# Sliding-window mask for the first tile of each step: a ScalarE-prepared copy with its own semaphore, read by the VectorE row-maximum pass

A Trainium2 kernel in raw Bass, reviewed for correctness before it was run.

## The reference

~~~python
import numpy as np
import jax
import jax.numpy as jnp
def _softmax(x, axis=-1):
    return jax.nn.softmax(x, axis=axis)
def _gelu(x):
    return jax.nn.gelu(x, approximate=True)
def _silu(x):
    return jax.nn.silu(x)
def _sigmoid(x):
    return jax.nn.sigmoid(x)
def _layernorm(x, axis=-1, eps=1e-05):
    m = jnp.mean(x, axis=axis, keepdims=True)
    v = jnp.var(x, axis=axis, keepdims=True)
    return (x - m) / jnp.sqrt(v + eps)
def _scatter_add(tgt, idx, src, axis=0):
    return tgt.at[idx].add(src)
def _segment_sum(src, seg, n):
    return jax.ops.segment_sum(src, seg, n)
kernel_name = 'mk_sandwich_d1_jaxref_r8_333c8b'
def setup_inputs(seed: int=0):
    np.random.seed(seed)
    _w = jnp.asarray
    def _L0_attn_setup():
        import jax, jax.numpy as jnp
        import numpy as np
        B, N, HID = (1, 256, 512)
        H, KVH, D, W = (32, 8, 128, 64)
        THETA = 10000.0
        GATE_NORM = 16.0
        def rope(x, pos):
            half = jnp.arange(D // 2, dtype=jnp.float32)
            inv = 1.0 / THETA ** (2.0 * half / D)
            fr = pos[:, None].astype(jnp.float32) * inv[None, :]
            emb = jnp.concatenate([fr, fr], axis=-1)
            cos, sin = (jnp.cos(emb)[None, None], jnp.sin(emb)[None, None])
            x1, x2 = jnp.split(x, 2, axis=-1)
            rot = jnp.concatenate([-x2, x1], axis=-1)
            return x * cos + rot * sin
        def gla_scan(q, k, v, g):
            qt, kt, vt, gt = (jnp.moveaxis(t, 2, 0) for t in (q, k, v, g))
            b, h = (q.shape[0], q.shape[1])
            S0 = jnp.zeros((b, h, D, D), jnp.float32)
            def step(S, x):
                q_t, k_t, v_t, g_t = x
                S = S * jnp.exp(g_t)[..., None] + k_t[..., None] * v_t[..., None, :]
                return (S, jnp.einsum('bhk,bhkv->bhv', q_t, S))
            _, o = jax.lax.scan(step, S0, (qt, kt, vt, gt))
            return jnp.moveaxis(o, 0, 2)
        def sliding_window_attn(q, k, v):
            b, h, n, d = q.shape
            nb = n // W
            qb = q.reshape(b, h, nb, W, d)
            def two_blocks(x):
                xb = x.reshape(b, h, nb, W, d)
                prev = jnp.concatenate([jnp.zeros_like(xb[:, :, :1]), xb[:, :, :-1]], axis=2)
                return jnp.concatenate([prev, xb], axis=3)
            kb, vb = (two_blocks(k), two_blocks(v))
            scores = jnp.einsum('bhnqd,bhnkd->bhnqk', qb, kb) / jnp.sqrt(jnp.float32(d))
            a = jnp.arange(W)[:, None]
            c = jnp.arange(2 * W)[None, :]
            rel = a + W - c
            base = (rel >= 0) & (rel <= W)
            blk = jnp.arange(nb)[:, None, None]
            keypos = (blk - 1) * W + c[None]
            mask = base[None] & (keypos >= 0)
            scores = jnp.where(mask[None, None], scores, -jnp.inf)
            p = jax.nn.softmax(scores, axis=-1)
            ob = jnp.einsum('bhnqk,bhnkd->bhnqd', p, vb)
            return ob.reshape(b, h, n, d)
        key = jax.random.key(seed)
        ks = jax.random.split(key, 5)
        s = 0.02
        return {'hidden_states': jax.random.normal(ks[0], (B, N, HID), jnp.float32), 'Wq': jax.random.normal(ks[1], (HID, H * D), jnp.float32) * s, 'Wk': jax.random.normal(ks[2], (HID, KVH * D), jnp.float32) * s, 'Wv': jax.random.normal(ks[3], (HID, KVH * D), jnp.float32) * s, 'Wo': jax.random.normal(ks[4], (H * D, HID), jnp.float32) * s}
    _L0_attn_in = _L0_attn_setup()
    def _L0_ffn_setup():
        import jax, jax.numpy as jnp
        import numpy as np
        NF4_CODE = jnp.array([-1.0, -0.6961928009986877, -0.5250730514526367, -0.39491748809814453, -0.28444138169288635, -0.18477343022823334, -0.09105003625154495, 0.0, 0.07958029955625534, 0.16093020141124725, 0.24611230194568634, 0.33791524171829224, 0.44070982933044434, 0.5626170039176941, 0.7229568362236023, 1.0], dtype=jnp.float32)
        BLOCKSIZE = 64
        def nf4_quant_dequant(w):
            shape = w.shape
            flat = w.reshape(-1, BLOCKSIZE)
            absmax = jnp.max(jnp.abs(flat), axis=1, keepdims=True)
            normalized = flat / jnp.where(absmax == 0, 1.0, absmax)
            bounds = (NF4_CODE[:-1] + NF4_CODE[1:]) * 0.5
            idx = jnp.searchsorted(bounds, normalized)
            return (NF4_CODE[idx] * absmax).reshape(shape)
        key = jax.random.key(seed)
        k1, k2, k3, kx = jax.random.split(key, 4)
        D, H = (512, 1376)
        scale = 0.02
        w1 = jax.random.normal(k1, (H, D), jnp.float32) * scale
        w2 = jax.random.normal(k2, (H, D), jnp.float32) * scale
        w3 = jax.random.normal(k3, (D, H), jnp.float32) * scale
        x = jax.random.normal(kx, (2, 256, D), jnp.float32)
        return {'x': x, 'w1': w1, 'w2': w2, 'w3': w3}
    _L0_ffn_in = _L0_ffn_setup()
    _d = {'L0_attn_hidden_states': _L0_attn_in['hidden_states'], 'L0_attn_Wq': _L0_attn_in['Wq'], 'L0_attn_Wk': _L0_attn_in['Wk'], 'L0_attn_Wv': _L0_attn_in['Wv'], 'L0_attn_Wo': _L0_attn_in['Wo'], 'L0_ffn_w1': _L0_ffn_in['w1'], 'L0_ffn_w2': _L0_ffn_in['w2'], 'L0_ffn_w3': _L0_ffn_in['w3']}
    _x0 = _d['L0_attn_hidden_states']
    _d['L0_attn_hidden_states'] = jax.random.normal(jax.random.fold_in(jax.random.key(seed), 1), (2, 1024, 512), dtype=_x0.dtype)
    del _x0
    return _d
def reference(L0_attn_hidden_states, L0_attn_Wq, L0_attn_Wk, L0_attn_Wv, L0_attn_Wo, L0_ffn_w1, L0_ffn_w2, L0_ffn_w3):
    def _L0_attn_ref(hidden_states, Wq, Wk, Wv, Wo):
        import jax, jax.numpy as jnp
        import numpy as np
        B, N, HID = (1, 256, 512)
        H, KVH, D, W = (32, 8, 128, 64)
        THETA = 10000.0
        GATE_NORM = 16.0
        def rope(x, pos):
            half = jnp.arange(D // 2, dtype=jnp.float32)
            inv = 1.0 / THETA ** (2.0 * half / D)
            fr = pos[:, None].astype(jnp.float32) * inv[None, :]
            emb = jnp.concatenate([fr, fr], axis=-1)
            cos, sin = (jnp.cos(emb)[None, None], jnp.sin(emb)[None, None])
            x1, x2 = jnp.split(x, 2, axis=-1)
            rot = jnp.concatenate([-x2, x1], axis=-1)
            return x * cos + rot * sin
        def gla_scan(q, k, v, g):
            qt, kt, vt, gt = (jnp.moveaxis(t, 2, 0) for t in (q, k, v, g))
            b, h = (q.shape[0], q.shape[1])
            S0 = jnp.zeros((b, h, D, D), jnp.float32)
            def step(S, x):
                q_t, k_t, v_t, g_t = x
                S = S * jnp.exp(g_t)[..., None] + k_t[..., None] * v_t[..., None, :]
                return (S, jnp.einsum('bhk,bhkv->bhv', q_t, S))
            _, o = jax.lax.scan(step, S0, (qt, kt, vt, gt))
            return jnp.moveaxis(o, 0, 2)
        def sliding_window_attn(q, k, v):
            b, h, n, d = q.shape
            nb = n // W
            qb = q.reshape(b, h, nb, W, d)
            def two_blocks(x):
                xb = x.reshape(b, h, nb, W, d)
                prev = jnp.concatenate([jnp.zeros_like(xb[:, :, :1]), xb[:, :, :-1]], axis=2)
                return jnp.concatenate([prev, xb], axis=3)
            kb, vb = (two_blocks(k), two_blocks(v))
            scores = jnp.einsum('bhnqd,bhnkd->bhnqk', qb, kb) / jnp.sqrt(jnp.float32(d))
            a = jnp.arange(W)[:, None]
            c = jnp.arange(2 * W)[None, :]
            rel = a + W - c
            base = (rel >= 0) & (rel <= W)
            blk = jnp.arange(nb)[:, None, None]
            keypos = (blk - 1) * W + c[None]
            mask = base[None] & (keypos >= 0)
            scores = jnp.where(mask[None, None], scores, -jnp.inf)
            p = jax.nn.softmax(scores, axis=-1)
            ob = jnp.einsum('bhnqk,bhnkd->bhnqd', p, vb)
            return ob.reshape(b, h, n, d)
        b, n, _ = hidden_states.shape
        grp = H // KVH
        q = hidden_states @ Wq
        k = hidden_states @ Wk
        v = hidden_states @ Wv
        g = k
        q = q.reshape(b, n, H, D).transpose(0, 2, 1, 3)
        k = k.reshape(b, n, KVH, D).transpose(0, 2, 1, 3)
        v = v.reshape(b, n, KVH, D).transpose(0, 2, 1, 3)
        g = g.reshape(b, n, KVH, D).transpose(0, 2, 1, 3)
        k = jnp.repeat(k, grp, axis=1)
        v = jnp.repeat(v, grp, axis=1)
        g = jnp.repeat(g, grp, axis=1)
        sq, sk, sv = (q, k, v)
        qs = jax.nn.softmax(q.astype(jnp.float32), axis=-1)
        ks_ = jax.nn.softmax(k.astype(jnp.float32), axis=-1)
        gs = jax.nn.log_sigmoid(g.astype(jnp.float32)) / GATE_NORM
        o_lin = gla_scan(qs, ks_, v.astype(jnp.float32), gs)
        pos = jnp.arange(n)
        sq = rope(sq, pos)
        sk = rope(sk, pos)
        y = sliding_window_attn(sq, sk, sv)
        o_ = 0.5 * y + 0.5 * o_lin
        o_ = o_.astype(jnp.bfloat16).astype(jnp.float32)
        o = o_.transpose(0, 2, 1, 3).reshape(b, n, H * D) @ Wo
        return o
    def _L0_ffn_ref(x, w1, w2, w3):
        import jax, jax.numpy as jnp
        import numpy as np
        NF4_CODE = jnp.array([-1.0, -0.6961928009986877, -0.5250730514526367, -0.39491748809814453, -0.28444138169288635, -0.18477343022823334, -0.09105003625154495, 0.0, 0.07958029955625534, 0.16093020141124725, 0.24611230194568634, 0.33791524171829224, 0.44070982933044434, 0.5626170039176941, 0.7229568362236023, 1.0], dtype=jnp.float32)
        BLOCKSIZE = 64
        def nf4_quant_dequant(w):
            shape = w.shape
            flat = w.reshape(-1, BLOCKSIZE)
            absmax = jnp.max(jnp.abs(flat), axis=1, keepdims=True)
            normalized = flat / jnp.where(absmax == 0, 1.0, absmax)
            bounds = (NF4_CODE[:-1] + NF4_CODE[1:]) * 0.5
            idx = jnp.searchsorted(bounds, normalized)
            return (NF4_CODE[idx] * absmax).reshape(shape)
        dq1 = nf4_quant_dequant(w1)
        dq2 = nf4_quant_dequant(w2)
        dq3 = nf4_quant_dequant(w3)
        gate = jnp.einsum('bsd,hd->bsh', x, dq1)
        up = jnp.einsum('bsd,hd->bsh', x, dq2)
        h = jax.nn.silu(gate) * up
        return jnp.einsum('bsh,dh->bsd', h, dq3)
    x = L0_attn_hidden_states
    x = x + _layernorm(_L0_attn_ref(_layernorm(x, axis=-1), L0_attn_Wq, L0_attn_Wk, L0_attn_Wv, L0_attn_Wo), axis=-1)
    x = x + _layernorm(_L0_ffn_ref(_layernorm(x, axis=-1), L0_ffn_w1, L0_ffn_w2, L0_ffn_w3), axis=-1)
    return x
_drawn_inputs = setup_inputs
def setup_inputs(seed=0):
    import zlib
    import numpy as np
    out = dict(_drawn_inputs(seed))
    spreads = {}
    factors = {}
    for name, (base, spread) in spreads.items():
        noise = np.random.default_rng([zlib.crc32(name.encode()), seed]).standard_normal(out[name].shape)
        drawn = base * np.exp(spread * noise) if base else spread * noise
        out[name] = jnp.asarray(drawn.astype(out[name].dtype))
    for name, factor in factors.items():
        out[name] = (out[name] * factor).astype(out[name].dtype)
    return out
~~~

## The kernel before

This version passed the check below.

Parts that the change does not touch are left out, as marked.

~~~python
from contextlib import ExitStack
import numpy as np
import concourse.bass as bass
from concourse import mybir
F32 = mybir.dt.float32
F16 = mybir.dt.float16
BF16 = mybir.dt.bfloat16
ALU = mybir.AluOpType
ACT = mybir.ActivationFunctionType
AX = mybir.AxisListType
P = 128
HID = 512
NC = HID // P
HEADS, KVH = 32, 8
GRP = HEADS // KVH
BATCH, SEQ, WIN = 2, 1024, 64
TILES = BATCH * SEQ // P
TPB = SEQ // P
STEP = 4
TURNS = KVH * TILES
STEPS = TURNS // STEP
FFN = 1376
FC = (FFN + P - 1) // P
FLAST = FFN - (FC - 1) * P
QW = GRP * P
KVW = 2 * P
WW = QW + KVW + HID
WSCALE = 256.0
HSCALE = 16.0
ATT_SCALE = float(P) ** -0.5
EPS = 1e-5
MASKED = -1e30
BLK = 64
# ... lines 34 to 37 left out
CODE = np.array([-1.0, -0.6961928009986877, -0.5250730514526367, -0.39491748809814453,
# ... lines 39 to 41 left out
BOUND = ((CODE[:-1] + CODE[1:]) * np.float32(0.5)).astype(np.float32)
DELTA = (CODE[1:] - CODE[:-1]).astype(np.float32)
class Tile:
# ... lines 45 to 48 left out
    def back(self, lag):
        q = self.p - lag
        return Tile(self.i + q // STEP, q % STEP) if q // STEP else Tile(self.i, q)
    def count(self):
        return self.i * STEP + (self.p + 1)
# ... lines 54 to 66 left out
def layer(nc, x, wq, wk, wv, wo, wf, cosc, sinc, winmask, causal, cumsum, identc, keepc, dq, out):
# ... lines 68 to 77 left out
    with ExitStack() as whole:
        def sbw(name, shape, dt):
            return whole.enter_context(nc.sbuf_tensor(name, shape, dt))
        def sem(name):
            return whole.enter_context(nc.semaphore(name))
# ... lines 83 to 86 left out
        bank = [whole.enter_context(nc.psum_tensor(f"bank{j}", [P, 512], F32)) for j in range(8)]
# ... lines 88 to 94 left out
def attention(nc, sem, bank, rows, xh, xl, ident, stats, x_rows, wq_v, wk_v, wv_v, wo_v, wf_v, wf_p, dq_v, dq_p,
              cosc, sinc, winmask, causal, cumsum, identc, keepc):
    with ExitStack() as ctx:
        def sb(name, shape, dt=F32):
            return ctx.enter_context(nc.sbuf_tensor(name, shape, dt))
# ... lines 100 to 102 left out
        sin = sb("sin", [P, 2, STEP, 2, P // 2])
        win = sb("win", [P, 2, 512], BF16)
        identb = sb("identb", [P, P], BF16)
        cau = sb("cau", [P, 512], BF16)
# ... lines 107 to 117 left out
        qtT = sb("qtT", [P, 2, 2, GRP, WIN])
        pr = sb("pr", [P, 2, 512])
        pa = sb("pa", [P, 2, 512])
        oT = sb("oT", [P, 2, GRP, 2, WIN], BF16)
        kc = sb("kc", [P, 2, P])
        ks = sb("ks", [P, 2, P])
        kabs = sb("kabs", [P, 2, P])
        gh = sb("gh", [P, 2, P], F16)
        gl = sb("gl", [P, 2, P], F16)
        ke = sb("ke", [P, 2, P])
        edT = sb("edT", [P, 2, 130])
        kt = sb("kt", [P, 2, P])
        ktT = sb("ktT", [P, 2, P])
        krT = sb("krT", [P, 4, WIN])
        va = sb("va", [P, 4, P])
        vm = sb("vm", [P, 4, P])
        sr = sb("sr", [P, 2, P])
        em = sb("em", [P, 2, 1])
        kmx = sb("kmx", [P, 2, 1])
        nkm = sb("nkm", [P, 2, 1])
        ksum = sb("ksum", [P, 2, 1])
        rks = sb("rks", [P, 2, 1])
        qmx = sb("qmx", [P, 2, GRP])
        nqm = sb("nqm", [P, 2, GRP])
        qsum = sb("qsum", [P, 2, GRP])
        rq = sb("rq", [P, 2, GRP])
        pmx = sb("pmx", [P, 2, GRP])
        psm = sb("psm", [P, 2, GRP])
        rp = sb("rp", [P, 2, GRP])
        gate = sb("gate", [P, 1])
        f_raw = sb("f_raw", [P, NF4_PIECE])
        f_abs = sb("f_abs", [P, NF4_PIECE])
        f_nrm = sb("f_nrm", [P, NF4_PIECE])
        f_max = sb("f_max", [P, 2, NF4_PIECE // BLK])
        f_safe = sb("f_safe", [P, NF4_PIECE // BLK])
        f_rec = sb("f_rec", [P, NF4_PIECE // BLK])
        f_s = sb("f_s", [P, 8, NF4_PIECE])
        f_acc = sb("f_acc", [P, NF4_PIECE])
        f_dq = sb("f_dq", [P, NF4_PIECE])
        PQ, PKV, X0, X1, SC, SM, PO, PW = bank
        kneg = PKV[:, 2 * P:3 * P]
        ked = SM[:, 0:P]
        su = SM[:, 0:P]
        names = """q_done kv_done small_done qrT_done at_done sc_done pt_done u_done qsT_done ktT_done o_done
            wo_done v_ev ke_ev e1_ev l1_ev q_exp dec_ev krT_ev qrT_ev p_exp ktT_ev oT_ev
            kmx_d nkm_a kabs_ev kneg_d krope_d g_d gl_d rks_d kt_d qmx_d nqm_a qrope_d rq_d qt_d pmx_d
            rp_d pm_d pa_ev su_d em_d sr_d acc_d qrope_p krope_p qn_p pn_p
            wqk_sc wqk_hi wqk_lo wo_sc wo_hi wo_lo raw_a raw_b consts z_id
            x_st x_mv x_var x_sd x_rs x_shift x_norm x_turned x_hi x_lo zeroed id_in
            f_in f_absd f_maxd f_safed f_recd f_nrmd f_sd f_ad f_dqd f_out f_rin f_rest f_rout""".split()
        s = {n: sem("s_" + n) for n in names}
        part_columns = ((0, 256), (256, 512), (512, 768), (QW + KVW, WW))
        def part_of(job, part):
            lo, hi = part_columns[part]
            src = raw_qkv[:, lo:hi] if part < 3 else raw_o[:]
            kind, n = ("wqk", job * 3 + (part + 1)) if part < 3 else ("wo", job + 1)
            return src, lo, hi, s[kind + "_sc"], s[kind + "_hi"], s[kind + "_lo"], n
        x_in = [sem(f"x_in{g}") for g in range(TILES // STEP)]
        x_bank = bank[0:4]
        acc = rows
        t_index = lambda t: t.i % (TILES // STEP)
        block = ctx.enter_context(nc.Block())
        @block.sync
        def _(sp):
            def load_x(g):
                ts = slice(g * STEP, (g + 1) * STEP)
                sp.dma_start(rows[:, ts, :], x_rows[:, ts, :]).then_inc(x_in[g], 16)
            def load_weights(c, k, job):
                if not (isinstance(job, int) and job == 0):
                    sp.wait_ge(s["wqk_lo"], job * 3)
                sp.dma_start(raw_qkv[:, 0:QW], wq_v[c, k]).then_inc(s["raw_a"], 16)
                sp.dma_start(raw_qkv[:, QW:QW + P], wk_v[c, k]).then_inc(s["raw_a"], 16)
                sp.dma_start(raw_qkv[:, QW + P:], wv_v[c, k]).then_inc(s["raw_a"], 16)
                if not (isinstance(job, int) and job == 0):
                    sp.wait_ge(s["wo_lo"], job)
                sp.dma_start(raw_o[:], wo_v[c, k]).then_inc(s["raw_b"], 16)
            def load_piece(i, n):
                if not (isinstance(i, int) and i == 0):
                    sp.wait_ge(s["f_nrmd"], n)
                sp.dma_start(f_raw[:], wf_p[:, i, :]).then_inc(s["f_in"], 16)
            def store_piece(i):
                sp.wait_ge(s["f_dqd"], i + 1)
                sp.dma_start(dq_p[:, i, :], f_dq[:]).then_inc(s["f_out"], 16)
            sp.dma_start(f_dq[:, 0:NF4_REST], wf_v[:, STEPS * NF4_PIECE:]).then_inc(s["f_rin"], 16)
            load_x(0)
            sp.dma_start(ident[:], identc).then_inc(s["id_in"], 16)
# ... lines 204 to 211 left out
            for job in range(2, NC):
                load_weights(job, 0, job)
            sp.wait_ge(s["f_rest"], 5 + 29 + 1)
            sp.dma_start(dq_v[:, STEPS * NF4_PIECE:], f_dq[:, 0:NF4_REST]).then_inc(s["f_rout"], 16)
            load_piece(0, 0)
            for c in range(NC):
# ... lines 218 to 226 left out
            store_piece(STEPS - 1)
            sp.wait_ge(s["f_out"], 16 * STEPS)
            sp.wait_ge(s["f_rout"], 16)
        @block.gpsimd
        def _(pool):
            nc.gpsimd.memset(vm[:], 0.0).then_inc(s["z_id"], 1)
            def rotate_q(t):
                r = t.p % 2
                wait_tile(pool, s["qrope_d"], t)
                nc.gpsimd.tensor_tensor(qc[:, r, :], qc[:, r, :], qs[:, r, :], ALU.add).then_inc(s["qrope_p"], 1)
            def rotate_k(t):
                r = t.p % 2
                wait_tile(pool, s["krope_d"], t)
                nc.gpsimd.tensor_tensor(kc[:, r, :], kc[:, r, :], ks[:, r, :], ALU.add).then_inc(s["krope_p"], 1)
            def softmax_q(t):
                r = t.p % 2
# ... lines 243 to 256 left out
            def nf4_add(t):
                for k in NF4_STEPS[t.p]:
                    pool.wait_ge(s["f_sd"], t.i * 15 + (k + 1))
                    if k == 1:
                        if not (isinstance(t.i, int) and t.i == 0):
                            pool.wait_ge(s["f_dqd"], t.i)
                        nc.gpsimd.tensor_tensor(f_acc[:], f_s[:, 0, :], f_s[:, 1, :], ALU.add).then_inc(s["f_ad"], 1)
                    elif k > 1:
                        pool.wait_ge(s["f_ad"], t.i * 14 + (k - 1))
                        nc.gpsimd.tensor_tensor(f_acc[:], f_acc[:], f_s[:, k % 8, :], ALU.add).then_inc(s["f_ad"], 1)
            def split_wo(job):
                src, lo, hi, scaled, high, _, n = part_of(job, 3)
# ... lines 269 to 287 left out
                    nf4_add(l1)
                    softmax_p(l1)
                if t.real():
                    split_low(t.i + NC, t.p)
                if isinstance(t.i, int) and t.i == 0:
                    for g in ((0, 1), (2,), (3,), ())[t.p]:
                        clear(g)
            pool.wait_ge(s["x_norm"], TILES)
            turns(pool, 1, turn)
        @block.scalar
        def _(act):
            def k_exps(t):
                r = t.p % 2
                wait_tile(act, s["kv_done"], t)
                wait_tile(act, s["krope_d"], t)
                wait_tile(act, s["o_done"], t, 3)
                nc.scalar.activation(va[:, t.p, :], PKV[:, P:2 * P], ACT.Copy, scale=0.5 / WSCALE)
                nc.scalar.activation(vm[0:WIN, t.p, :], PKV[0:WIN, P:2 * P], ACT.Copy, scale=0.5 / WSCALE)
                nc.scalar.activation(vm[WIN:P, (t.p + 1) % 4, :], PKV[WIN:P, P:2 * P], ACT.Copy, scale=0.5 / WSCALE)\
                    .then_inc(s["v_ev"], 1)
                wait_tile(act, s["kmx_d"], t)
                nc.scalar.activation(nkm[:, r, :], kmx[:, r, :], ACT.Copy, scale=1.0 / WSCALE).then_inc(s["nkm_a"], 1)
                wait_tile(act, s["nkm_a"], t)
                nc.scalar.activation(ke[:, r, :], PKV[:, 0:P], ACT.Exp, bias=nkm[:, r, :], scale=1.0 / WSCALE,
                                     accum_out=ksum[:, r, :]).then_inc(s["ke_ev"], 1)
                nc.scalar.activation(kabs[:, r, :], PKV[:, 0:P], ACT.Abs, scale=1.0 / WSCALE).then_inc(s["kabs_ev"], 1)
                wait_tile(act, s["kabs_ev"], t)
                nc.scalar.activation(kabs[:, r, :], kabs[:, r, :], ACT.Exp, scale=-1.0).then_inc(s["e1_ev"], 1)
                wait_tile(act, s["e1_ev"], t)
                nc.scalar.activation(kabs[:, r, :], kabs[:, r, :], ACT.Ln, bias=1.0).then_inc(s["l1_ev"], 1)
            def q_exps(t):
                r = t.p % 2
                wait_tile(act, s["qmx_d"], t)
                nc.scalar.activation(nqm[:, r, :], qmx[:, r, :], ACT.Copy, scale=1.0 / WSCALE).then_inc(s["nqm_a"], 1)
                wait_tile(act, s["nqm_a"], t)
                wait_tile(act, s["qrope_d"], t)
                wait_tile(act, s["qsT_done"], t, 2)
                for h in range(GRP):
                    last = nc.scalar.activation(qe[:, r, h * P:(h + 1) * P], PQ[:, h * P:(h + 1) * P], ACT.Exp,
                                                bias=nqm[:, r, h:h + 1], scale=1.0 / WSCALE,
                                                accum_out=qsum[:, r, h:h + 1])
                last.then_inc(s["q_exp"], 1)
            def decays(t):
                r = t.p % 2
                wait_tile(act, s["small_done"], t)
                nc.scalar.activation(krT[:, 1 - r, :], SM[:, 260:260 + WIN], ACT.Copy)
                wait_tile(act, s["sc_done"], t, 1)
                nc.scalar.activation(krT[:, 2 + r, :], SM[:, 260 + WIN:260 + P], ACT.Copy).then_inc(s["krT_ev"], 1)
                wait_tile(act, s["qt_d"], t, 2)
                wait_tile(act, s["sr_d"], t, 1)
                nc.scalar.activation(edT[:, r, :], SM[:, P:P + 130], ACT.Exp)
                nc.scalar.activation(ked, ked, ACT.Exp, scale=-1.0).then_inc(s["dec_ev"], 1)
            def copy_qrT(t):
                wait_tile(act, s["qrT_done"], t)
                wait_tile(act, s["sc_done"], t, 2)
                nc.scalar.activation(qrT[:, t.p % 2].rearrange("p b h n -> p h b n"),
                                     X0[:].rearrange("p (h b n) -> p h b n", h=GRP, b=2), ACT.Copy)\
                    .then_inc(s["qrT_ev"], 1)
            def p_exps(t):
                r = t.p % 2
                wait_tile(act, s["pmx_d"], t)
                wait_tile(act, s["pt_done"], t, 2)
                for j in range(GRP):
                    last = nc.scalar.activation(pr[:, r, j * P:(j + 1) * P], SC[:, j * P:(j + 1) * P], ACT.Exp,
                                                bias=pmx[:, r, j:j + 1], scale=-1.0,
                                                accum_out=psm[:, r, j:j + 1])
                last.then_inc(s["p_exp"], 1)
            def copy_pa(t):
                wait_tile(act, s["pt_done"], t)
                wait_tile(act, s["o_done"], t, 2)
                nc.scalar.activation(pa[:, t.p % 2, :], X1[:], ACT.Copy).then_inc(s["pa_ev"], 1)
            def copy_ktT(t):
                wait_tile(act, s["ktT_done"], t)
                nc.scalar.activation(ktT[:, t.p % 2, :], SM[:, 0:P], ACT.Copy).then_inc(s["ktT_ev"], 1)
            def nf4_abs(t):
                i = t.i
                if t.p == 0:
                    act.wait_ge(s["f_in"], i * 16 + 16)
                    if isinstance(i, int) and i == 0:
                        act.wait_ge(s["f_rest"], 35)
                    else:
                        act.wait_ge(s["f_maxd"], i)
                    nc.scalar.activation(f_abs[:], f_raw[:], ACT.Abs).then_inc(s["f_absd"], 1)
            def split_high(i, job, part):
                src, lo, hi, scaled, high, _, n = part_of(job, part)
                if part == 0:
                    act.wait_ge(s["raw_a"], (job + 1) * 48)
                if part == 3:
                    act.wait_ge(s["raw_b"], (job + 1) * 16)
                nc.scalar.activation(src, src, ACT.Copy, scale=WSCALE).then_inc(scaled, 1)
                if not (isinstance(i, int) and i <= 0):
                    act.wait_ge(s["q_done"] if part < 3 else s["wo_done"], i * STEP)
                act.wait_ge(scaled, n)
                nc.scalar.activation(wh[:, job % 8, lo:hi], src, ACT.Copy).then_inc(high, 1)
            def copy_o(t):
                wait_tile(act, s["o_done"], t)
                wait_tile(act, s["wo_done"], t, 2)
                nc.scalar.activation(oT[:, t.p % 2].rearrange("p h b n -> p b h n"),
                                     PO[:].rearrange("p (b h n) -> p b h n", b=2, h=GRP), ACT.Copy)\
                    .then_inc(s["oT_ev"], 1)
            def turn(t):
                l1, l2, l3 = t.back(1), t.back(2), t.back(3)
                if l3.real():
                    copy_o(l3)
                if l1.real():
                    q_exps(l1)
                    decays(l1)
                    copy_qrT(l1)
                if t.real():
                    k_exps(t)
                    nf4_abs(t)
                if l2.real():
                    copy_pa(l2)
                if l1.real():
                    p_exps(l1)
                if t.real():
                    split_high(t.i, t.i + NC, t.p)
                if l1.real():
                    copy_ktT(l1)
            _, _, sd, rs = stats
            def x_deviation(g):
                ts = slice(g * STEP, (g + 1) * STEP)
                act.wait_ge(s["x_var"], g + 1)
                nc.scalar.activation(sd[:, ts], sd[:, ts], ACT.Sqrt).then_inc(s["x_sd"], 1)
            x_deviation(0)
            for g in range(TILES // STEP):
                ts = range(g * STEP, (g + 1) * STEP)
                act.wait_ge(s["x_shift"], g + 1)
                for t in ts:
                    if t >= STEP:
                        act.wait_ge(s["x_turned"], t - STEP + 1)
                    nc.scalar.activation(xn[:, t % STEP, :], rows[:, t, :], ACT.Identity, scale=rs[:, t:t + 1],
                                         bias=xshift[:, t:t + 1]).then_inc(s["x_norm"], 1)
                if g + 1 < TILES // STEP:
                    x_deviation(g + 1)
                for t in ts:
                    act.wait_ge(s["x_turned"], t + 1)
                    nc.scalar.activation(xh[:, :, t, :], x_bank[t % 4][:].rearrange("p (c n) -> p c n", c=NC),
                                         ACT.Copy).then_inc(s["x_hi"], 1)
                for part in range(3):
                    split_high(-1, g, part)
            act.preload_act_table_set("natural_log_exp_and_others")
            turns(act, 3, turn)
        @block.vector
        def _(dve):
# ... lines 433 to 464 left out
                nc.vector.tensor_reduce(qmx[:, r, :], PQ[:].rearrange("p (h n) -> p h n", h=GRP), AX.X, ALU.max,
                                        negate=True).then_inc(s["qmx_d"], 1)
                wait_tile(dve, s["qrT_done"], t, 2)
                rope(t, PQ[:], GRP, qc[:, r, :], qs[:, r, :], s["qrope_d"])
            def gla_k(t):
                r = t.p % 2
                wait_tile(dve, s["ke_ev"], t)
                nc.vector.reciprocal(rks[:, r, :], ksum[:, r, :]).then_inc(s["rks_d"], 1)
                wait_tile(dve, s["rks_d"], t)
                wait_tile(dve, s["dec_ev"], t)
                wait_tile(dve, s["u_done"], t, 2)
                nc.vector.scalar_tensor_tensor(out=kt[:, r, :], in0=ke[:, r, :], scalar=rks[:, r, :], in1=ked,
                                               op0=ALU.mult, op1=ALU.mult).then_inc(s["kt_d"], 1)
            def gla_q(t):
                r = t.p % 2
                wait_tile(dve, s["qsT_done"], t)
                wait_tile(dve, s["dec_ev"], t)
                wait_tile(dve, s["o_done"], t, 2)
                nc.vector.tensor_tensor(qtT[:, r].rearrange("p b h n -> p h b n"),
                                        X0[:].rearrange("p (h b n) -> p h b n", h=GRP, b=2),
                                        edT[:, r, 0:P].rearrange("p (b n) -> p b n", b=2).unsqueeze(1)
                                        .to_broadcast([P, GRP, 2, WIN]), ALU.mult)\
                    .then_inc(s["qt_d"], 1)
            def q_sums(t):
                r = t.p % 2
                wait_tile(dve, s["q_exp"], t)
                wait_tile(dve, s["qn_p"], t, 2)
                nc.vector.reciprocal(rq[:, r, :], qsum[:, r, :]).then_inc(s["rq_d"], 1)
            def p_max(t):
                r = t.p % 2
                mask = win[:, 1, :] if t.p else win[:, t.i % 2, :]
                wait_tile(dve, s["sc_done"], t)
                nc.vector.memset(gate[:], 0.0)
                for j in range(GRP):
                    sl = slice(j * P, (j + 1) * P)
                    last = nc.vector.tensor_tensor_reduce(SC[:, sl], SC[:, sl], mask[:, sl], -1.0, -MASKED, ALU.add,
                                                          ALU.min, pmx[:, r, j:j + 1])
                last.then_inc(s["pmx_d"], 1)
            def p_sums(t):
                r = t.p % 2
                wait_tile(dve, s["p_exp"], t)
                wait_tile(dve, s["pn_p"], t, 2)
                nc.vector.reciprocal(rp[:, r, :], psm[:, r, :]).then_inc(s["rp_d"], 1)
            def merge(t):
                wait_tile(dve, s["at_done"], t)
                wait_tile(dve, s["pn_p"], t)
                v = pr[:, t.p % 2, :]
                half = lambda a: a.rearrange("p (h n) -> p h n", h=GRP)[:, 0:2, 0:WIN]
                nc.vector.scalar_tensor_tensor(out=half(v), in0=half(X1[:]), scalar=0.0, in1=half(v),
                                               op0=ALU.max, op1=ALU.add)
                nc.vector.scalar_tensor_tensor(out=v[:, 2 * P:], in0=X1[:, 2 * P:], scalar=0.0, in1=v[:, 2 * P:],
                                               op0=ALU.max, op1=ALU.add).then_inc(s["pm_d"], 1)
            def state(t):
                r, nxt = t.p % 2, t.back(-1)
                wait_tile(dve, s["u_done"], t)
                nc.vector.tensor_tensor(su, SM[:, 0:P], sr[:, r, :], ALU.add).then_inc(s["su_d"], 1)
                if not nxt.real():
                    return
                wait_tile(dve, s["dec_ev"], nxt)
                scale = edT[:, 1 - r, P:P + 1]
                if nxt.p == 0:
                    nc.vector.tensor_tensor(em[:, 0, :], scale, keep[:, nxt.i % 2:nxt.i % 2 + 1] if isinstance(nxt.i, int)
                                            else keep[:].unsqueeze(2)[:, nxt.i % 2, :], ALU.mult).then_inc(s["em_d"], 1)
                    dve.wait_ge(s["em_d"], nxt.i)
                    scale = em[:, 0, :]
                wait_tile(dve, s["su_d"], t)
                nc.vector.tensor_scalar(sr[:, 1 - r, :], su, edT[:, r, P - 1:P], scale, ALU.mult, ALU.mult)\
                    .then_inc(s["sr_d"], 1)
            def add_out(t):
# ... lines 534 to 536 left out
                a = acc[:].rearrange("p (g q) n -> p g q n", q=STEP)[:, t_index(t), t.p, :]
                nc.vector.tensor_tensor(a, PW[:], a, ALU.add).then_inc(s["acc_d"], 1)
            def nf4_blocks(i):
                dve.wait_ge(s["f_absd"], i + 1)
                fmax = f_max[:, i % 2, :]
                nc.vector.tensor_reduce(fmax, f_abs[:].rearrange("p (b n) -> p b n", n=BLK), AX.X, ALU.max)\
                    .then_inc(s["f_maxd"], 1)
                dve.wait_ge(s["f_maxd"], i + 1)
                nc.vector.scalar_tensor_tensor(out=f_safe[:], in0=fmax, scalar=0.0, in1=fmax,
                                               op0=ALU.is_equal, op1=ALU.add).then_inc(s["f_safed"], 1)
                dve.wait_ge(s["f_safed"], i + 1)
                nc.vector.reciprocal(f_rec[:], f_safe[:]).then_inc(s["f_recd"], 1)
            def nf4(t):
                i = t.i
                if t.p == 0:
                    dve.wait_ge(s["f_in"], i * 16 + 16)
                    raw3 = f_raw[:].rearrange("p (b n) -> p b n", n=BLK)
                    dve.wait_ge(s["f_recd"], i + 1)
                    nc.vector.tensor_tensor(f_nrm[:].rearrange("p (b n) -> p b n", n=BLK), raw3,
                                            f_rec[:].unsqueeze(2).to_broadcast([P, NF4_PIECE // BLK, BLK]), ALU.mult)\
                        .then_inc(s["f_nrmd"], 1)
                    dve.wait_ge(s["f_nrmd"], i + 1)
                for k in NF4_STEPS[t.p]:
                    if k >= 8:
                        dve.wait_ge(s["f_ad"], i * 14 + max(k - 8, 1))
                    elif not (isinstance(i, int) and i == 0):
                        dve.wait_ge(s["f_ad"], i * 14 - (6 - k if k < 7 else 0))
                    nc.vector.tensor_scalar(f_s[:, k % 8, :], f_nrm[:], float(BOUND[k]), float(DELTA[k]),
                                            ALU.is_gt, ALU.mult).then_inc(s["f_sd"], 1)
            def nf4_end(i):
                dve.wait_ge(s["f_ad"], i * 14 + 14)
                if isinstance(i, int) and i == 0:
                    dve.wait_ge(s["f_rout"], 16)
                else:
                    dve.wait_ge(s["f_out"], i * 16)
                nc.vector.scalar_tensor_tensor(
                    out=f_dq[:].rearrange("p (b n) -> p b n", n=BLK), in0=f_acc[:].rearrange("p (b n) -> p b n", n=BLK),
                    scalar=float(CODE[0]), in1=f_max[:, i % 2, :].unsqueeze(2).to_broadcast([P, NF4_PIECE // BLK, BLK]),
                    op0=ALU.add, op1=ALU.mult).then_inc(s["f_dqd"], 1)
            def turn(t):
                l1, l2, l3 = t.back(1), t.back(2), t.back(3)
# ... lines 578 to 608 left out
            def nf4_rest():
# ... lines 610 to 614 left out
                def then(ins):
                    nonlocal done
                    done += 1
                    ins.then_inc(s["f_rest"], 1)
                    dve.wait_ge(s["f_rest"], done)
                dve.wait_ge(s["f_rin"], 16)
                then(nc.vector.scalar_tensor_tensor(out=f_abs[:, 0:n], in0=f_dq[:, 0:n], scalar=-1.0, in1=f_dq[:, 0:n],
                                                    op0=ALU.mult, op1=ALU.max))
                then(nc.vector.tensor_reduce(f_max[:, 1, 0:b], blocks(f_abs), AX.X, ALU.max))
                then(nc.vector.scalar_tensor_tensor(out=f_safe[:, 0:b], in0=f_max[:, 1, 0:b], scalar=0.0,
                                                    in1=f_max[:, 1, 0:b], op0=ALU.is_equal, op1=ALU.add))
                then(nc.vector.reciprocal(f_rec[:, 0:b], f_safe[:, 0:b]))
                then(nc.vector.tensor_tensor(blocks(f_nrm), blocks(f_dq), spread(f_rec), ALU.mult))
                then(nc.vector.tensor_scalar(f_acc[:, 0:n], f_nrm[:, 0:n], float(BOUND[0]), float(DELTA[0]),
                                             ALU.is_gt, ALU.mult))
                for k in range(1, 15):
                    then(nc.vector.tensor_scalar(f_abs[:, 0:n], f_nrm[:, 0:n], float(BOUND[k]), float(DELTA[k]),
                                                 ALU.is_gt, ALU.mult))
                    then(nc.vector.tensor_tensor(f_acc[:, 0:n], f_acc[:, 0:n], f_abs[:, 0:n], ALU.add))
                then(nc.vector.scalar_tensor_tensor(out=blocks(f_dq), in0=blocks(f_acc), scalar=float(CODE[0]),
                                                    in1=spread(f_max[:, 1]), op0=ALU.add, op1=ALU.mult))
            def x_statistics(g):
                st, mv, sd, _ = stats
# ... lines 638 to 645 left out
                ts = slice(g * STEP, (g + 1) * STEP)
                nc.vector.tensor_scalar(sd[:, ts], mv[:, ts, 1], EPS, None, ALU.add).then_inc(s["x_var"], 1)
            def x_scales(g):
                _, mv, sd, rs = stats
# ... lines 650 to 669 left out
            nc.vector.tensor_copy(identb[:], ident[:]).then_inc(s["z_id"], 1)
            nc.vector.tensor_copy(win[:], f_s[:, 0:2, :]).then_inc(s["z_id"], 1)
            nc.vector.tensor_copy(cau[:], f_s[:, 2, :]).then_inc(s["z_id"], 1)
            nc.vector.tensor_copy(cumh[:], cum[:]).then_inc(s["z_id"], 1)
# ... lines 674 to 677 left out
        def _(pe):
# ... lines 679 to 724 left out
            def project_out(t):
# ... lines 726 to 728 left out
                wait_tile(pe, s["acc_d"], t, 1)
                sl = slot(t)
                for h in range(GRP):
                    for k, w in enumerate((wh, wl)):
                        last = nc.tensor.matmul(PW[:], oT[:, t.p % 2, h].rearrange("p b n -> p (b n)"),
                                                w[:, sl + h, QW + KVW:WW],
                                                start=(h == 0 and k == 0), stop=(h == GRP - 1 and k == 1))
                last.then_inc(s["wo_done"], 1)
            def project(t, dst, lo, hi, done):
                sl = slot(t)
                n = 0
                for c in range(NC):
                    for a, w in ((xh, wh), (xh, wl), (xl, wh)):
                        av = a[:].rearrange("p c (g q) n -> p c g q n", q=STEP)[:, c, t_index(t), t.p, :]
                        last = nc.tensor.matmul(dst, av, w[:, sl + c, lo:hi], start=(n == 0), stop=(n == 3 * NC - 1))
                        n += 1
                last.then_inc(done, 1)
# ... lines 746 to 754 left out
            def scores(t):
# ... lines 756 to 760 left out
                for b in range(2):
                    high = 2 + r if b else 3 - r
                    keys = krT[:, low:high + 1:high - low, :]
                    for hp in range(2):
                        j = 2 * b + hp
                        last = nc.tensor.matmul(SC[:, j * P:(j + 1) * P],
                                                qrT[:, r, b, 2 * hp:2 * hp + 2, :].rearrange("p h n -> p (h n)"), keys,
                                                start=(j == 0), stop=(j == 3))
# ... lines 769 to 825 left out
def ffn(nc, sem, bank, rows, xh, xl, ident, stats, x_rows, out_rows, dq):
    with ExitStack() as ctx:
        def sb(name, shape, dt=F32):
            return ctx.enter_context(nc.sbuf_tensor(name, shape, dt))
# ... lines 830 to 849 left out
        r = {n: sem("res_" + n) for n in """att_st att_mv att_var att_sd att_rs att_shift
            new_st new_mv new_var new_sd new_rs new_shift z x1 xn turned high low""".split()}
        x_in = [sem(f"res_in{j}") for j in range(2 * STEP)]
        w_in = [sem(f"wt_in{j}") for j in range(4)]
        f = {n: sem("ffn_" + n) for n in "gate up sg hf hh hl y yq st mv var sd rs shift z za o oa".split()}
        f_out = [sem(f"ffn_out{q}") for q in range(STEP)]
        G, U, turn_bank, Y = bank[0], bank[1], bank[2:4], bank[4:8]
# ... lines 857 to 864 left out
        TURN_FROM = later + 1
# ... lines 866 to 895 left out
        with nc.Block() as block:
# ... lines 897 to 908 left out
            def _(sp):
# ... lines 910 to 936 left out
                def group(g):
                    for q in range(STEP):
                        after(sp, f["oa"] if q % 2 else f["o"], STEP // 2, g, q // 2 + 1)
                        out4 = out_rows.rearrange("p (g q) n -> p g q n", q=STEP)
                        sp.dma_start(out4[:, g, q, :], yo[:, q, :]).then_inc(f_out[q], 16)
                groups(sp, group)
                for q in range(STEP):
                    sp.wait_ge(f_out[q], 16 * (TILES // STEP))
            @block.tensor
            def _(pe):
# ... lines 947 to 1007 left out
            def _(act):
# ... lines 1009 to 1017 left out
                def normalise(kind, tiles):
                    act.wait_ge(r[kind + "_shift"], 2 if tiles[0] >= STEP else 1)
                    for t in tiles:
                        if kind == "new" and t >= STEP:
                            act.wait_ge(r["turned"], place[("x", t - STEP)] + 1)
                        nc.scalar.activation(xn[:, t % STEP, :] if kind == "new" else rows[:, t, :], rows[:, t, :],
                                             ACT.Identity, scale=norms[kind][3][:, t:t + 1],
                                             bias=shift[kind][:, t:t + 1]).then_inc(r["xn" if kind == "new" else "z"], 1)
                def group(g):
                    for c in range(FC):
# ... lines 1028 to 1045 left out
                        after(act, f["y"], FC, g, c - 1)
                        nc.scalar.activation(hh[0:n, c % 2, :], hf[0:n, c % 2, :], ACT.Copy).then_inc(f["hh"], 1)
                    after(act, f["var"], 1, g, 1)
                    nc.scalar.activation(ysd[:, :], ysd[:, :], ACT.Sqrt).then_inc(f["sd"], 1)
# ... lines 1050 to 1065 left out
            def _(dve):
# ... lines 1067 to 1074 left out
                def statistics(kind, g):
# ... lines 1076 to 1086 left out
                    nc.vector.tensor_scalar(sd[:, g * STEP:(g + 1) * STEP], mv[:, g * STEP:(g + 1) * STEP, 1], eps, None,
                                            ALU.add).then_inc(r[kind + "_var"], 1)
                def scales(kind, lo, hi):
                    _, mv, sd, rs = norms[kind]
# ... lines 1091 to 1097 left out
                def group(g):
# ... lines 1099 to 1136 left out
                    for n, q in enumerate(range(0, STEP, 2)):
                        after(dve, f["z"], STEP // 2, g, n + 1)
                        nc.vector.tensor_tensor(yo[:, q, :], yo[:, q, :], rows_of(g, q), ALU.add).then_inc(f["o"], 1)
                statistics("att", 0)
                scales("att", 0, 1)
# ... lines 1142 to 1153 left out
            def _(pool):
# ... lines 1155 to 1160 left out
                def group(g):
# ... lines 1162 to 1169 left out
                    for n, q in enumerate(range(1, STEP, 2)):
                        after(pool, f["za"], STEP // 2, g, n + 1)
                        nc.gpsimd.tensor_tensor(yo[:, q, :], yo[:, q, :], rows_of(g, q), ALU.add).then_inc(f["oa"], 1)
                residual(0)
                groups(pool, group)
# ... lines 1175 to 1211 left out
def kernel(L0_attn_hidden_states, L0_attn_Wq, L0_attn_Wk, L0_attn_Wv, L0_attn_Wo, L0_ffn_w1, L0_ffn_w2, L0_ffn_w3):
# ... lines 1213 to 1221 left out
    args = [nc.dram_tensor(k, v.shape, mybir.dt.from_np(v.dtype), kind="ExternalInput").ap() for k, v in arrays.items()]
    dq = nc.dram_tensor("dequantised", (3 * FFN * HID,), F32, kind="Internal").ap()
    out = nc.dram_tensor("out", (BATCH, SEQ, HID), F32, kind="ExternalOutput").ap()
# ... lines 1225 to 1227 left out
~~~

## The change

Only the first tile of a step can be the first tile of a sequence, and only its first query block then needs the stricter mask. ScalarE therefore copies the applicable 128 mask columns into a small fixed buffer, `win0`, once per step and signals `head_mask`. VectorE's `p_max` waits for that signal on tiles with `t.p == 0` and uses `win0` for the first two score groups. Every other group reads the ordinary mask `win[:, 1]` at a static address, so the masked reduction no longer needs a register-held operand offset.

~~~diff
--- before.py
+++ after.py
@@ -144,8 +144,9 @@
         pmx = sb("pmx", [P, 2, GRP])
         psm = sb("psm", [P, 2, GRP])
         rp = sb("rp", [P, 2, GRP])
         gate = sb("gate", [P, 1])
+        win0 = sb("win0", [P, P], BF16)
         f_raw = sb("f_raw", [P, NF4_PIECE])
         f_abs = sb("f_abs", [P, NF4_PIECE])
         f_nrm = sb("f_nrm", [P, NF4_PIECE])
         f_max = sb("f_max", [P, 2, NF4_PIECE // BLK])
@@ -163,9 +164,9 @@
             kmx_d nkm_a kabs_ev kneg_d krope_d g_d gl_d rks_d kt_d qmx_d nqm_a qrope_d rq_d qt_d pmx_d
             rp_d pm_d pa_ev su_d em_d sr_d acc_d qrope_p krope_p qn_p pn_p
             wqk_sc wqk_hi wqk_lo wo_sc wo_hi wo_lo raw_a raw_b consts z_id
             x_st x_mv x_var x_sd x_rs x_shift x_norm x_turned x_hi x_lo zeroed id_in
-            f_in f_absd f_maxd f_safed f_recd f_nrmd f_sd f_ad f_dqd f_out f_rin f_rest f_rout""".split()
+            f_in f_absd f_maxd f_safed f_recd f_nrmd f_sd f_ad f_dqd f_out f_rin f_rest f_rout head_mask""".split()
         s = {n: sem("s_" + n) for n in names}
         part_columns = ((0, 256), (256, 512), (512, 768), (QW + KVW, WW))
         def part_of(job, part):
             lo, hi = part_columns[part]
@@ -314,8 +315,11 @@
                 wait_tile(act, s["kabs_ev"], t)
                 nc.scalar.activation(kabs[:, r, :], kabs[:, r, :], ACT.Exp, scale=-1.0).then_inc(s["e1_ev"], 1)
                 wait_tile(act, s["e1_ev"], t)
                 nc.scalar.activation(kabs[:, r, :], kabs[:, r, :], ACT.Ln, bias=1.0).then_inc(s["l1_ev"], 1)
+            def head_mask(t):
+                if t.p == 0:
+                    nc.scalar.activation(win0[:], win[:, t.i % 2, 0:P], ACT.Copy).then_inc(s["head_mask"], 1)
             def q_exps(t):
                 r = t.p % 2
                 wait_tile(act, s["qmx_d"], t)
                 nc.scalar.activation(nqm[:, r, :], qmx[:, r, :], ACT.Copy, scale=1.0 / WSCALE).then_inc(s["nqm_a"], 1)
@@ -395,8 +399,9 @@
                     copy_qrT(l1)
                 if t.real():
                     k_exps(t)
                     nf4_abs(t)
+                    head_mask(t)
                 if l2.real():
                     copy_pa(l2)
                 if l1.real():
                     p_exps(l1)
@@ -491,14 +496,17 @@
                 wait_tile(dve, s["qn_p"], t, 2)
                 nc.vector.reciprocal(rq[:, r, :], qsum[:, r, :]).then_inc(s["rq_d"], 1)
             def p_max(t):
                 r = t.p % 2
-                mask = win[:, 1, :] if t.p else win[:, t.i % 2, :]
+                if t.p == 0:
+                    dve.wait_ge(s["head_mask"], t.i + 1)
+                    nc.vector.memset(gate[:], 0.0)
                 wait_tile(dve, s["sc_done"], t)
                 nc.vector.memset(gate[:], 0.0)
                 for j in range(GRP):
                     sl = slice(j * P, (j + 1) * P)
-                    last = nc.vector.tensor_tensor_reduce(SC[:, sl], SC[:, sl], mask[:, sl], -1.0, -MASKED, ALU.add,
+                    mask = win[:, 1, sl] if t.p or j >= 2 else win0[:]
+                    last = nc.vector.tensor_tensor_reduce(SC[:, sl], SC[:, sl], mask, -1.0, -MASKED, ALU.add,
                                                           ALU.min, pmx[:, r, j:j + 1])
                 last.then_inc(s["pmx_d"], 1)
             def p_sums(t):
                 r = t.p % 2
~~~

## The check

The check is the build for the chip, then a run in the instruction-level simulator with its race detector on. The run must end, and the outputs must be finite and agree with the reference within bounds. The ways it can end:

A. it passes
B. a data race: two accesses to the same memory (SBUF, PSUM or DRAM) that nothing orders, a PSUM bank conflict among them
C. a semaphore race: a wait that different increments can meet, or an increment or clear that is not ordered with a wait and can change what the wait sees
D. deadlock or hang: instructions wait on each other for ever, whether the build finds the cycle, the simulator stops, or the run times out
E. NaN or inf turns up in an output or on the way
F. wrong values: finite, but they differ from the reference by more than the check allows
G. a read of memory that was never written or still holds another tile's data, or an access out of bounds
H. the build refuses the kernel: no space, an operand or instruction that the hardware rules do not allow, or a check of the builder such as low-precision accumulation
I. the chip stops the program with an error

## The review, before the run

**`win0`, write then read.** ScalarE writes it in `head_mask(t)` with `.then_inc(s["head_mask"], 1)`. VectorE reads it in `p_max` after `dve.wait_ge(s["head_mask"], t.i + 1)`. There is one increment per step, under `if t.real()` and `t.p == 0`, giving 32 over STEPS = 32. Step i waits for i + 1, so the last wait is 32. ScalarE is the only incrementer, so no other increment can satisfy the wait.

**`win0`, overwrite while in use.** There is one buffer and no explicit release, so this is the first suspicion.
- `head_mask` of step i+1 runs in ScalarE turn (i+1, 0).
- In turn (i, 1) ScalarE already ran `p_exps(l1)` with l1 = (i, 0), which starts with `wait_tile(act, s["pmx_d"], t)`.
- `pmx_d` is raised by the j = 3 reduction, after the j = 0 and 1 reads of `win0` on the same in-order engine.
- The next write therefore follows the last read, and a second buffer is not needed.

**`win`, a new reader.** Previously `p_max` on VectorE read the mask; now ScalarE reads it too. The write is VectorE's `nc.vector.tensor_copy(win[:], f_s[:, 0:2, :])` in the prologue. ScalarE shows no direct wait on `z_id`. However, `k_exps(t)` runs just before `head_mask(t)` and waits for `krope_d` and `kmx_d` of tile (0, 0). VectorE raises those later in its own program order, so the copy has landed. No visible line writes `win` afterwards.

**Deadlock.** `p_max(i, 0)` already waited for `sc_done` of that tile. The scores need `krT`, which ScalarE writes in `decays(l1)` in turn (i, 1), after `head_mask` in turn (i, 0). The new wait is implied by an old one and adds no cycle. In the tail no tile of step 32 is real, so neither side runs.

**Mask values.** Score group j = 2*b + hp, so j = 0, 1 are query block 0 and j = 2, 3 are block 1.
- For b = 0 the second key slot is `3 - r`, the previous tile's second half. It is absent only at a sequence start.
- For b = 1 both key blocks belong to this tile, so `win[:, 0, 256:]` should equal `win[:, 1, 256:]`.
- j = 0 and j = 1 differ only in head pair, with the same (h, n) rows and key order. Reusing columns 0:128 for j = 1 is right if the mask repeats over head pairs.
- Odd i selects `win[:, 1, 0:P]`, the ordinary mask. Even i is a sequence start, because a sequence is eight tiles, or two steps.
- The host code that builds `winmask` is not shown. The reference mask has no head dependence, so any correct earlier mask has these equalities.

**Numerics.** A ScalarE Copy from bf16 to bf16 passes through fp32 and is exact. -1e30 as rounded to bf16 stays finite.

**`gate`.** On `t.p == 0` two memsets of `gate` now follow each other on VectorE, with only a foreign wait between them. Nothing reads `gate`, and writes of one in-order engine land in order. The kernel already depends on that order wherever only `last` carries an increment. Only a detector that flags same-engine write-after-write would object.

**Build rules.**
- `win[:, t.i % 2, 0:P]` on ScalarE has the same form as the existing `wh[:, job % 8, lo:hi]` there.
- `win0[:]` is [128, 128] bf16, the same shape and dtype as the old `mask[:, sl]`.
- SBUF grows by 256 bytes per partition. The listed buffers plus estimates for the hidden ones come to about 200 KiB, against roughly 208 KiB usable per the Trainium skill's page "SBUF — State Buffer".
- Counted semaphores reach about 141 of the 256 on the core, of which some are reserved.
- Copy is among the filler functions that the skill's ScalarE page puts in every table set, so no table switch is added.

**Unchanged.** `SC` is still written by PE and reduced after `sc_done`. The `pmx` indices and `pmx_d` counts are as before.

**Least trust.** The back-to-back `gate` memsets come first, then the unseen layout of `winmask`.

A 0.87, B 0.05, C 0.01, D 0.01, E 0.01, F 0.02, G 0.01, H 0.02, I 0.00

Forecast: A

## The result

The version failed with a data race.

~~~text
RaceCondition: Single-core race (core 0)
WRITE(gate) without proper synchronization with prior op WRITE(gate) which is DVE instruction #128, but this WRITE is only synchronized with DVE instructions through #126.
Prior Instruction I-1486 : DVE Memset wait:S[s_head_mask]>=1 out=[dt.float32@gate_set:[[1, 128], [1, 1]]] mode=Const constant=0 
Current Instruction I-1488 : DVE Memset wait:S[s_sc_done]>=1 out=[dt.float32@gate_set:[[1, 128], [1, 1]]] mode=Const constant=0 
~~~

## The repair

A later version passed the same check. Against the failing version:

~~~diff
--- before.py
+++ after.py
@@ -491,21 +491,18 @@
                                         .to_broadcast([P, GRP, 2, WIN]), ALU.mult)\
                     .then_inc(s["qt_d"], 1)
             def q_sums(t):
                 r = t.p % 2
                 wait_tile(dve, s["q_exp"], t)
                 wait_tile(dve, s["qn_p"], t, 2)
                 nc.vector.reciprocal(rq[:, r, :], qsum[:, r, :]).then_inc(s["rq_d"], 1)
             def p_max(t):
                 r = t.p % 2
-                if t.p == 0:
-                    dve.wait_ge(s["head_mask"], t.i + 1)
-                    nc.vector.memset(gate[:], 0.0)
                 wait_tile(dve, s["sc_done"], t)
                 nc.vector.memset(gate[:], 0.0)
                 for j in range(GRP):
                     sl = slice(j * P, (j + 1) * P)
                     mask = win[:, 1, sl] if t.p or j >= 2 else win0[:]
                     last = nc.vector.tensor_tensor_reduce(SC[:, sl], SC[:, sl], mask, -1.0, -MASKED, ALU.add,
                                                           ALU.min, pmx[:, r, j:j + 1])
                 last.then_inc(s["pmx_d"], 1)
             def p_sums(t):
@@ -759,18 +756,20 @@
                     pe.wait_ge(s["wqk_lo"], (t.i + NC) * 3)
                 wait_tile(pe, s["kabs_ev"], t, 1)
                 wait_tile(pe, s["gl_d"], t, 1)
                 project(t, PKV[:, 0:KVW], QW, QW + KVW, s["kv_done"])
             def scores(t):
                 r = t.p % 2
                 wait_tile(pe, s["krT_ev"], t)
                 wait_tile(pe, s["qrT_ev"], t)
                 wait_tile(pe, s["p_exp"], t, 1)
+                if t.p == 0:
+                    pe.wait_ge(s["head_mask"], t.i + 1)
                 low = 1 - r
                 for b in range(2):
                     high = 2 + r if b else 3 - r
                     keys = krT[:, low:high + 1:high - low, :]
                     for hp in range(2):
                         j = 2 * b + hp
                         last = nc.tensor.matmul(SC[:, j * P:(j + 1) * P],
                                                 qrT[:, r, b, 2 * hp:2 * hp + 2, :].rearrange("p h n -> p (h n)"), keys,
                                                 start=(j == 0), stop=(j == 3))
~~~

## Which parts matter

Each of these was run through the same check:

- only the part of the repair at lines 500 to 502 (from `if t.p == 0:`) of the failing version: passed the check
- only the part of the repair at lines 768 to 768 (from `low = 1 - r`) of the failing version: failed with a data race, as before

## Why

The fault is the first tile's extra write to `gate`. In `p_max`, tiles with `t.p == 0` now run this before the existing code:

`dve.wait_ge(s["head_mask"], t.i + 1)`
`nc.vector.memset(gate[:], 0.0)`

The old pair then follows: `wait_tile(dve, s["sc_done"], t)` and a second `nc.vector.memset(gate[:], 0.0)`. Both memsets write the same 128 partitions by one element.

The message fits step 0, tile 0. The prior memset carries `S[s_head_mask]>=1`, which is `t.i + 1` with `t.i = 0`. The current one carries `S[s_sc_done]>=1`, the count of the first tile. So the first `p_max` call already fails.

The first memset has no `.then_inc`, and no later VectorE increment before the second memset could report that it has finished. The wait on `sc_done` reaches back to VectorE only through VectorE increments that other engines had waited for. `scores` for tile 0 waits for `krT_ev` and `qrT_ev` of that tile, and neither depends on this memset. The tool states the result: the second write is synchronized "only" "with DVE instructions through #126", and the first memset is #128. Following it in VectorE's program order does not count as synchronization.

The version before had one `gate` memset per tile, and successive ones were ordered by a chain across engines:
- the j = 3 reduction of tile t, after that tile's memset on VectorE, raises `pmx_d`;
- `p_exps(t)` on ScalarE waits for `pmx_d` and raises `p_exp`;
- `scores(t+1)` on PE has `wait_tile(pe, s["p_exp"], t, 1)` and then leads to `sc_done`;
- the memset of tile t+1 waits for that `sc_done`.

Two memsets inside one call have no such chain between them.

The repair has two parts. Deleting the three lines from `if t.p == 0:` in `p_max` removes the first write; this part alone passed the check. It is a cure, not a silencing, because the unordered pair no longer exists. The other part adds `pe.wait_ge(s["head_mask"], t.i + 1)` to `scores`. Alone it failed with the same race, since both memsets were still there.

Without the VectorE wait, `win0` is still written before it is read. ScalarE runs `head_mask` in turn (i, 0) and `decays` of that tile in turn (i, 1). `decays` raises `krT_ev`, `scores` waits for it, and `p_max` waits for `sc_done`. The passing run of the deletion alone agrees with this. The PE wait only states that order explicitly and is not needed for this check.

Two things are not settled. The call order of VectorE's `turn` is left out, so it is not shown which instructions #126 and #127 are. It is also not shown whether the first memset of a later step would have raced with the previous tile's memset; the tool stopped at step 0. Keeping the `head_mask` wait and moving it to the remaining memset, or giving the first memset an increment that the second waits for, would probably pass too (not run).

## On a chip

Probably no harm on a chip: both memsets write the same constant 0.0, and no printed line reads `gate`, so either order leaves the same bytes. This rests on the code. The Trainium skill's VectorE page reports stale same-engine reads when no wait separates two instructions, but nothing shown measures two such writes, and no chip run is shown.

## The review in hindsight

The review found the exact spot, called it the place of least trust, and still gave B 0.05 and forecast A. The step that went wrong is "writes of one in-order engine land in order. The kernel already depends on that order wherever only `last` carries an increment."

The second sentence was not checked against the case at hand: the ScalarE and VectorE loops printed are no precedent for two overlapping writes. Where only `last` carries an increment there, the writes go to disjoint slices: `qe[:, r, h * P:(h + 1) * P]`, `pmx[:, r, j:j + 1]`, `SC[:, sl]`. Those loops rely on a later increment covering earlier instructions, not on two overlapping writes with nothing between. PE's matmul loops do write one PSUM region repeatedly, but as accumulation.

In several places where VectorE touches the same bytes again, the kernel waits on its own engine: `wait_tile(dve, s["su_d"], t)`, `dve.wait_ge(s["f_maxd"], i + 1)`, and in `nf4_rest` a wait after every instruction. That habit, though most of those pairs are a write and then a read, was evidence that the check may want a semaphore even on one engine. The wait between the memsets was rightly called foreign, but the review did not go on to ask whether `sc_done` leads back to the first memset. It does not.

The deadlock paragraph's remark that the new wait "is implied by an old one" was right, and the passing deletion bears it out. It also showed that the added wait and memset could simply go.

## What to carry to other kernels

When a change adds a second write to a scratch cell that VectorE, ScalarE or GpSimd already writes, treat the two as a pair that needs a semaphore path or an explicit drain between them, even on the same engine and even if nobody reads the cell. Trace whether the wait between them depends on an increment carried by the first write or by a later instruction that the engine itself executes (an increment on a nop does not show completion); a wait on another engine's unrelated progress does not count. Before adding a wait, check whether an existing one already implies it. Here the new wait needed no instruction of its own, and the memset added with it was the race.
